# A change to a kernel

A Trainium2 kernel in raw Bass. Each change is traced through the code before it is run; then its result is given, and at the end why.

## The inputs

The reference program's inputs, by name, type and shape:

~~~text
x: float32 [32, 256, 256]
adj: float32 [32, 256, 256]
nodemask: float32 [32, 256]
L0_gnn_W: float32 [256, 512]
L1_gnn_W1: float32 [512, 256]
L1_gnn_b1: float32 [512]
L1_gnn_gamma: float32 [512]
L1_gnn_beta: float32 [512]
L1_gnn_W2: float32 [256, 512]
L1_gnn_b2: float32 [256]
L2_gnn_Wqk: float32 [256, 512]
L2_gnn_Wv: float32 [256, 256]
L3_gnn_Wv: float32 [256, 256]
L3_gnn_bv: float32 [256]
L3_gnn_aw: float32 [512, 1]
L3_gnn_ab: float32 [1]
L3_gnn_Wk: float32 [3, 256, 256]
L3_gnn_bk: float32 [3, 256]
~~~

## The kernel

This version passes the check below. Parts that the changes do not touch are left out, as marked.

~~~python
import math
import concourse.bass as bass
from concourse import mybir
from contextlib import ExitStack
F32 = mybir.dt.float32
F32R = mybir.dt.float32r
ALU = mybir.AluOpType
ACT = mybir.ActivationFunctionType
AX = mybir.AxisListType
P = 128
B, N, F = 32, 256, 256
KN = N // P
KF = F // P
H1 = 512
KH = H1 // P
NO = N + 2
RING = 4
MIN_SKEW, MAX_SKEW = -2, 3
EPS_DEG, EPS_LN, EPS_SUM = 1e-6, 1e-5, 1e-12
TINY = 1.2e-38
SLOPE = 0.2
NEWTON_A = 0.5 ** (1 / 3)
NEWTON_S = 1.5 / NEWTON_A
class Batch:
    def __init__(self, i, c):
        self.i, self.c = i, c
        self.is_first = isinstance(i, int) and c == 0
    def number(self):
        return self.i * RING + self.c
    def count(self, n, k):
        return self.i * (RING * n) + (self.c * n + k)
    def done(self):
        return self.count(1, 1)
    def before(self, d=0):
        return self.count(1, -d)
    def slot(self, ring):
        return self.c % ring
    def dma_done(self, ring):
        return self.i * (16 * RING // ring) + 16 * (self.c // ring + 1)
class Step:
    def __init__(self, sem, k, n):
        self.sem, self.k, self.n = sem, k, n
    def done(self, b):
        return b.count(self.n, self.k + 1)
def steps_of(eng, stages):
    def run(batch):
        for stage, skew in stages:
            b = batch(skew)
            if b:
                stage(b)
    head = MAX_SKEW + 1
    rounds = (B + MIN_SKEW - head) // RING
    for t in range(MIN_SKEW, head):
        run(lambda skew, t=t: Batch(0, t - skew) if t >= skew else None)
    with eng.Fori(0, rounds) as i:
        for u in range(RING):
            run(lambda skew, u=u: Batch(i, head + u - skew))
    for t in range(head + rounds * RING, B + MAX_SKEW):
        run(lambda skew, t=t: Batch(0, t - skew) if t - skew < B else None)
def resnorm_kernel(nc, at_d, xt_d, xm_d, w_l0_d, w1_d, w2_d, wqk_d, wv2_d, w3_d, wv3_d,
                   aw_d, cols_d, b2_d, bk_d, ab_d, ident_d, out_d):
    ctx = ExitStack()
    with ctx:
        def sb(name, shape, dt=F32):
            return ctx.enter_context(nc.sbuf_tensor(name, shape, dt))
        def sem(name):
            return ctx.enter_context(nc.semaphore(name))
        def sems(names):
            return [sem(n) for n in names.split()]
# ... lines 70 to 96 left out
        ht = sb("ht", [P, 2, KN, N], F32R)
        cnt, be0, be = sb("cnt", [P, KN]), sb("be0", [P, KN]), sb("be", [P, KN])
        wcol = sb("wcol", [P, KN, 2], F32R)
        dn, dpos, dmax, drec = sb("dn", [P, KN]), sb("dpos", [P, KN]), sb("dmax", [P, KN]), sb("drec", [P, KN])
        dnr = sb("dnr", [P, KN])
        dnb = sb("dnb", [P, KN, P])
        hb = sb("hb", [P, KN, N])
        hbh, hbl = sb("hbh", [P, KN, N], F32R), sb("hbl", [P, KN, N], F32R)
        x1 = sb("x1", [P, KN, F])
        nm1 = sb("nm1", [P, KN])
        ra0, ra1, ra2, ra3, rah = [sb(f"ra{n}", [P, KN]) for n in "0123h"]
        nt0, nt1, nt2, nt3, nth = [sb(f"nt{n}", [P, KN]) for n in "0123h"]
        nm0, nm2, nm3 = sb("nm0", [P, KN]), sb("nm2", [P, KN]), sb("nm3", [P, KN])
        x1h, x1l = sb("x1h", [P, KN, F], F32R), sb("x1l", [P, KN, F], F32R)
        sh, sl = sb("sh", [P, KN, N], F32R), sb("sl", [P, KN, N], F32R)
        sxh, sxl = sb("sxh", [P, KF, N], F32R), sb("sxl", [P, KF, N], F32R)
        r1 = sb("r1", [P, KH, N])
        r1h, r1l = sb("r1h", [P, KH, N], F32R), sb("r1l", [P, KH, N], F32R)
        sq = sb("sq", [P, KH, N])
        sq1 = sb("sq1", [P, N])
        mu1, mq1, var1, vc1 = sb("mu1", [P, KN]), sb("mq1", [P, KN]), sb("var1", [P, KN]), sb("vc1", [P, KN])
        lvh, rsh = sb("lvh", [P, KN]), sb("rsh", [P, KN])
        u = sb("u", [P, KN, F])
        uh, ul = sb("uh", [P, KN, F], F32R), sb("ul", [P, KN, F], F32R)
        t1 = sb("t1", [P, KN, F])
        bn1, mv1, lv1, rs1 = sb("bn1", [P, KN, 6]), sb("mv1", [P, KN, 2]), sb("lv1", [P, KN]), sb("rs1", [P, KN])
        x2 = sb("x2", [P, 2, KN, F])
# ... lines 124 to 133 left out
        x3 = sb("x3", [P, 2, KN, F])
        x3th, x3tl = sb("x3th", [P, KF, N], F32R), sb("x3tl", [P, KF, N], F32R)
# ... lines 136 to 147 left out
        def over(tile, k):
            return tile.rearrange("p a b -> p (a b)").rearrange("p (k f) -> p k f", k=k)
# ... lines 150 to 154 left out
        bank = [ctx.enter_context(nc.psum_tensor(f"bank{i}", [P, 512], F32)) for i in range(8)]
        A0, B0, A1, B1, A2, B2, A3, B3 = bank
        DN = A0[:, 264:264 + 2 * KN].rearrange("p (m c) -> p m c", c=2)
        def tiles(ps, n=KN, w=F):
            return ps[:, 0:n * w].rearrange("p (m f) -> p m f", f=w)
        def f(ap):
            return ap.bitcast(F32)
        def chain(name, n):
            s = sem(name)
            return [Step(s, k, n) for k in range(n)]
# ... lines 165 to 184 left out
        s_dnmm, s_dnb, s_dntr, s_hb, s_hbh = sems(
            "dn_done dnb_ready dnb_transposed hb_ready hbh_ready")
        s_hbl = sem("hbl_ready")
        s_smm, s_sh, s_sl, s_sxmm, s_sxh = sems(
            "s_done sh_ready sl_ready sx_done sxh_ready")
# ... lines 190 to 193 left out
        s_u, s_uh, s_ul, s_x1b, s_ymm = sems(
            "u_ready uh_ready ul_ready x1b_ready y_done")
        s_t1, s_x2, s_x2mh, s_x2ml = sems(
            "t1_ready x2_ready x2mh_ready x2ml_ready")
        s_x2tr, s_x2th, s_x2tl, s_qvmm, s_qv = sems(
            "x2_transposed x2th_ready x2tl_ready qv_done qv_ready")
        s_aggmm, s_w2, s_wb, s_wtr, s_esum = sems(
            "agg_done w_ready wb_ready w_transposed exps_ready")
        s_t2, s_x3 = sems(
            "t2_ready x3_ready")
        s_x3tr, s_x3th, s_x3tl, s_y2mm, s_y2h = sems(
            "x3_transposed x3th_ready x3tl_ready y2_done y2h_ready")
# ... lines 206 to 209 left out
        s_y01mm, s_y01, s_y0b, s_p2mm, s_z3 = sems(
            "y01_done y01_ready y0b_ready p2_done z3_ready")
        s_z3h, s_z3l, s_p1mm, s_r3, s_t3 = sems(
            "z3h_ready z3l_ready p1_done r3_ready t3_ready")
# ... lines 214 to 227 left out
        def mask_of(b, m):
            return xm[:, b.slot(RING), KN * F + m:KN * F + m + 1]
        def ready(eng, s, b):
            if isinstance(s, Step):
                eng.wait_ge(s.sem, s.done(b))
            else:
                eng.wait_ge(s, b.done())
        def reuse(eng, s, b):
            if not b.is_first:
                eng.wait_ge(s, b.before())
# ... lines 238 to 240 left out
        def _(sp):
            def load_at(b):
                sp.dma_start(at[:, b.slot(RING), :, :], at_d[b.number(), :, :, :]).then_inc(at_in[b.slot(RING)], 16)
            def load_xt(b):
                sp.dma_start(xt[:, b.slot(2), :, :], xt_d[b.number(), :, :, :]).then_inc(xt_in[b.slot(2)], 16)
            def load_xm(b):
                sp.dma_start(xm[:, b.slot(RING), :], xm_d[b.number(), :, :]).then_inc(xm_in[b.slot(RING)], 16)
            for dst, src in ((w0_raw, w_l0_d), (cols[:, :], cols_d), (w1_raw, w1_d), (w2_raw, w2_d),
                             (ident[:, :], ident_d), (wqk_raw, wqk_d),
# ... lines 250 to 253 left out
            def load_x(b):
                if not (isinstance(b.i, int) and b.c < 2):
                    sp.wait_ge(s_x0tl, b.before(1))
                load_xt(b)
                if not (isinstance(b.i, int) and b.c < RING):
                    sp.wait_ge(s_w2, b.before(RING - 1))
                    sp.wait_ge(s_x2ml, b.before(RING - 1))
                load_xm(b)
            def load_adj(b):
                if not (isinstance(b.i, int) and b.c < RING):
                    sp.wait_ge(s_al, b.before(RING - 1))
                load_at(b)
            def store(b):
                ready(sp, s_xo, b)
                sp.dma_start(out_d[b.number(), :, :, :], xo[:, b.slot(2), :, :]).then_inc(stored[b.slot(2)], 16)
            steps_of(sp, [(load_x, -2), (load_adj, -2), (store, 3)])
            for s in stored:
                sp.wait_ge(s, 16 * B // 2)
        @block.tensor
        def _(pe):
            def mm(out, lhs, rhs, start, stop):
                return nc.tensor.matmul(out, lhs, rhs, start=start, stop=stop)
            def product(out, lhs, rhs, k_tiles):
                for k in range(k_tiles):
                    (lh, ll), (rh, rl) = lhs(k), rhs(k)
                    mm(out, lh, rh, k == 0, False)
                    mm(out, lh, rl, False, False)
                    last = mm(out, ll, rh, False, k == k_tiles - 1)
                return last
            def cut(m):
                return slice(m * P, (m + 1) * P)
            def transposes(ps, src):
                for m in range(KN):
                    for k in range(KF):
                        last = nc.tensor.transpose(tiles(ps)[:, k, cut(m)], src[:, m, cut(k)], ident[:, :])
                return last
            def constants():
                pe.wait_ge(s_w, 16 * n_weights)
                for m in range(KF):
                    for k in range(KF):
                        last = mm(tiles(A2)[:, m, :], wqk_raw[:, k, cut(m)], wqk_raw[:, KF + k, :], k == 0, k == KF - 1)
                last.then_inc(c_m, 1)
                pe.wait_ge(c_g, 1)
                pe.wait_ge(s_memset, 1)
                for k in range(KH):
                    last = mm(A1[:, 0:F], ones[:, :], g_raw[:, k, :], k == 0, k == KH - 1)
                last.then_inc(c_mean, 1)
                pe.wait_ge(c_bcast, 1)
                for k in range(KH):
                    last = mm(B1[:, 0:F], beta_b[:, k, :], w2_raw[:, k, :], k == 0, k == KH - 1)
                last.then_inc(c_c2, 1)
                for m in range(KF):
                    for k in range(KF):
                        last = mm(A3[:, 2 * m:2 * m + 2], wv3_raw[:, k, cut(m)], aw_raw[:, k, :], k == 0, k == KF - 1)
                last.then_inc(c_u, 1)
                for k in range(KF):
                    last = mm(B3[:, 0:2], bv_b[:, k, :], aw_raw[:, k, :], k == 0, k == KF - 1)
                last.then_inc(c_e, 1)
            def l0_y(b):
                ready(pe, s_x0tl, b)
                ready(pe, s_x0th, b)
                reuse(pe, s_r0, b)
                reuse(pe, s_hb, b)
                for m, ps in enumerate((A0, B0)):
                    last = product(ps[:, :], lambda k: (x0th[:, k, cut(m)], x0tl[:, k, cut(m)]),
                                   lambda k: (w0h[:, k, :], w0l[:, k, :]), KF)
                    last.then_inc(s_y0mm, 1)
            def l0_az(b):
                s = b.slot(RING)
                ready(pe, s_zl, b)
                ready(pe, s_atl, b)
                ready(pe, s_ath, b)
                for m, ps in enumerate((A0, B0)):
                    last = product(ps[:, 0:NO], lambda k: (ath[:, s, k, cut(m)], atl[:, s, k, cut(m)]),
                                   lambda k: (zh[:, k, :], zl[:, k, :]), KN)
                last.then_inc(s_azmm, 1)
            def l0_dn(b):
                h = b.slot(2)
                ready(pe, s_zl, b)
# ... lines 333 to 337 left out
                last.then_inc(s_dnmm, 1)
            def l0_dn_rows(b):
                ready(pe, s_dnb, b)
                ready(pe, s_r0, b)
                for m in range(KN):
                    last = nc.tensor.transpose(B0[:, cut(m)], dnb[:, m, :], ident[:, :])
                last.then_inc(s_dntr, 1)
            def l1_s(b):
                h = b.slot(2)
                ready(pe, s_hbl, b)
                ready(pe, s_hbh, b)
                ready(pe, s_ht, b)
                reuse(pe, s_t1, b)
                for m in range(KN):
                    for k in range(KN):
                        mm(tiles(A1)[:, m, :], ht[:, h, k, cut(m)], hbh[:, k, :], k == 0, False)
                        last = mm(tiles(A1)[:, m, :], ht[:, h, k, cut(m)], hbl[:, k, :], False, k == KN - 1)
                last.then_inc(s_smm, 1)
            def l1_sx(b):
                ready(pe, s_sl, b)
                ready(pe, s_sh, b)
                ready(pe, s_x1l, b)
                ready(pe, s_x1h, b)
                reuse(pe, s_u, b)
                for m in range(KF):
                    last = product(tiles(B1)[:, m, :], lambda k: (x1h[:, k, cut(m)], x1l[:, k, cut(m)]),
                                   lambda k: (sh[:, k, :], sl[:, k, :]), KN)
                last.then_inc(s_sxmm, 1)
            def l1_r(b):
                ready(pe, s_sxl, b)
                ready(pe, s_sxh, b)
                for m in range(KH):
                    last = product(tiles((A1, B1)[m // 2])[:, m % 2, :],
                                   lambda k: (w1h[:, k, cut(m)], w1l[:, k, cut(m)]),
                                   lambda k: (sxh[:, k, :], sxl[:, k, :]), KF)
                    if m % 2:
                        last.then_inc(s_rmm, 1)
            def l1_v(b):
                ready(pe, s_r1l2, b)
                ready(pe, s_r1l, b)
                for m, ps in enumerate((A1, B1)):
                    product(ps[:, 0:NO], lambda k: (r1h[:, k, cut(m)], r1l[:, k, cut(m)]),
                            lambda k: (gh[:, k, :], gl[:, k, :]), KH)
                ready(pe, s_sq1, b)
                for m, ps in enumerate((A1, B1)):
                    last = mm(ps[:, NO:NO + 1], sq1[:, cut(m)], ones[:, 0:1], True, True)
                last.then_inc(s_vmm, 1)
            def l1_y(b):
                ready(pe, s_ul, b)
                ready(pe, s_uh, b)
                for m in range(KN):
                    last = product(tiles(A1)[:, m, :], lambda k: (sh[:, k, cut(m)], sl[:, k, cut(m)]),
                                   lambda k: (uh[:, k, :], ul[:, k, :]), KN)
                last.then_inc(s_ymm, 1)
            def l2_tr(b):
                ready(pe, s_x2, b)
                reuse(pe, s_esum, b)
                transposes(A2, x2[:, b.slot(2), :, :]).then_inc(s_x2tr, 1)
            def l2_qv(b):
                ready(pe, s_x2tl, b)
                ready(pe, s_x2th, b)
                reuse(pe, s_w2, b)
                for m, ps in enumerate((B2, A2)):
                    last = product(ps[:, :], lambda k: (x2th[:, k, cut(m)], x2tl[:, k, cut(m)]),
                                   lambda k: (w2h[:, k, :], w2l[:, k, :]), KF)
                    last.then_inc(s_qvmm, 1)
            def l2_agg(b):
                s = b.slot(RING)
                ready(pe, s_x2ml, b)
                ready(pe, s_x2mh, b)
                ready(pe, s_qv, b)
                for m in range(KN):
                    last = product(tiles(B2)[:, m, :], lambda k: (ath[:, s, k, cut(m)], atl[:, s, k, cut(m)]),
                                   lambda k: (x2mh[:, k, :], x2ml[:, k, :]), KN)
                last.then_inc(s_aggmm, 1)
            def l2_w_rows(b):
                ready(pe, s_wb, b)
                for m in range(KN):
                    last = nc.tensor.transpose(A2[:, cut(m)], wb[:, m, :], ident[:, :])
                last.then_inc(s_wtr, 1)
            def l3_tr(b):
                ready(pe, s_x3, b)
                reuse(pe, s_r3, b)
                transposes(A3, x3[:, b.slot(2), :, :]).then_inc(s_x3tr, 1)
            def l3_y2(b):
                ready(pe, s_x3tl, b)
                ready(pe, s_x3th, b)
                reuse(pe, s_z3, b)
                for m, ps in enumerate((B3, A3)):
                    last = product(ps[:, 0:NO], lambda k: (x3th[:, k, cut(m)], x3tl[:, k, cut(m)]),
                                   lambda k: (w3h[:, k, 2 * F:3 * F + 2], w3l[:, k, 2 * F:3 * F + 2]), KF)
                    last.then_inc(s_y2mm, 1)
            def l3_si_rows(b):
                ready(pe, s_sib, b)
                ready(pe, s_y2l, b)
                for m in range(KN):
                    last = nc.tensor.transpose(B3[:, cut(m)], sib[:, m, :], ident[:, :])
                last.then_inc(s_sitr, 1)
            def l3_y01(b):
                ready(pe, s_y2l, b)
                ready(pe, s_ez, b)
                for m, ps in enumerate((A3, B3)):
                    last = product(ps[:, :], lambda k: (x3th[:, k, cut(m)], x3tl[:, k, cut(m)]),
                                   lambda k: (w3h[:, k, 0:2 * F], w3l[:, k, 0:2 * F]), KF)
                    last.then_inc(s_y01mm, 1)
# ... lines 443 to 447 left out
                for m, ps in enumerate((A3, B3)):
                    last = product(ps[:, 0:NO], lambda k: (alh[:, k, cut(m)], all_[:, k, cut(m)]),
                                   lambda k: (y2h[:, k, :], y2l[:, k, :]), KN)
                last.then_inc(s_p2mm, 1)
            def l3_p1(b):
                ready(pe, s_z3l, b)
                ready(pe, s_z3h, b)
                for m in range(KN):
                    last = product(tiles(A3)[:, m, :], lambda k: (alh[:, k, cut(m)], all_[:, k, cut(m)]),
                                   lambda k: (z3h[:, k, :], z3l[:, k, :]), KN)
                last.then_inc(s_p1mm, 1)
            stages = [
                (l0_y, 0), (l1_s, 1), (l3_tr, 3), (l2_tr, 2), (l1_sx, 1), (l3_y2, 3), (l2_qv, 2),
                (l3_si_rows, 3), (l2_agg, 2), (l1_r, 1), (l0_dn, 0), (l0_az, 0), (l3_y01, 3),
                (l2_w_rows, 2), (l3_p2, 3), (l0_dn_rows, 0), (l1_v, 1), (l3_p1, 3), (l1_y, 1),
            ]
            pe.wait_ge(c_wready, 1)
            constants()
            pe.wait_ge(c_const, 1)
            steps_of(pe, stages)
        @block.scalar
        def _(act):
            def copy(out, src, **kw):
                return nc.scalar.activation(out, src, ACT.Identity, **kw)
            def rstd_guess(lv, ra, mv, s_mv, s_lv, s_ra, b):
                ready(act, s_mv, b)
                nc.scalar.activation(lv[:, :], mv, ACT.Ln, bias=eps_ln[:, 0:1]).then_inc(s_lv.sem, 1)
                ready(act, s_lv, b)
                nc.scalar.activation(ra[:, :], lv[:, :], ACT.Exp, scale=-0.5,
                                     bias=ln_a[:, 0:1]).then_inc(s_ra.sem, 1)
            def normalise(t, rs, nm, out, s_nm, s_out, b):
                ready(act, s_nm, b)
                for m in range(KN):
                    last = copy(out[:, m, :], t[:, m, :], bias=nm[:, m:m + 1], scale=rs[:, m:m + 1])
                last.then_inc(s_out, 1)
            def constants():
                act.wait_ge(s_w, 16 * n_weights)
                copy(w0h[:, :, :], w0_raw)
                copy(w1h[:, :, :], w1_raw).then_inc(c_act, 1)
                act.wait_ge(c_gc, 1)
                copy(gh[:, :, 0:F], g_raw[:, :, :]).then_inc(c_act, 1)
                act.wait_ge(c_l2, 1)
                copy(w2h[:, :, :], l2_raw[:, :, :]).then_inc(c_act, 1)
                act.wait_ge(c_u3, 1)
                copy(w3h[:, :, :], w3_raw[:, :, :]).then_inc(c_act, 1)
            def l0_split_x(b):
                act.wait_ge(xt_in[b.slot(2)], b.dma_done(2))
                reuse_c = Batch(b.i, b.c)
                if not reuse_c.is_first:
                    act.wait_ge(s_y0mm, b.count(KN, 0))
                copy(x0th[:, :, :], xt[:, b.slot(2), :, :]).then_inc(s_x0th, 1)
            def l0_split_at(b):
                s = b.slot(RING)
                act.wait_ge(at_in[s], b.dma_done(RING))
                copy(ath[:, s, :, :], at[:, s, :, :]).then_inc(s_ath, 1)
            def l0_z(b):
                for m, ps in enumerate((A0, B0)):
                    act.wait_ge(s_y0mm, b.count(KN, m + 1))
                    if m == 0:
                        reuse(act, s_azmm, b)
                        reuse(act, s_x1, b)
                    copy(zh[:, m, 0:F], ps[:, F:2 * F])
                    copy(t0[:, m, :], ps[:, 0:F]).then_inc(s_zh, 1)
            def l0_rstd(b):
                rstd_guess(lv0, ra0, mv0[:, :, 1], s_mv0, s_lv0, s_ra0, b)
            def l0_x1(b):
                reuse(act, s_x1b, b)
                reuse(act, s_x1l, b)
                normalise(t0, rs0, nm0, x1, s_nm0, s_x1, b)
            def l0_x1h(b):
                ready(act, s_x1, b)
                reuse(act, s_sxmm, b)
                copy(x1h[:, :, :], x1[:, :, :]).then_inc(s_x1h, 1)
            def l0_hbh(b):
                ready(act, s_hb, b)
                reuse(act, s_smm, b)
                copy(hbh[:, :, :], hb[:, :, :]).then_inc(s_hbh, 1)
            def l1_sh(b):
                ready(act, s_smm, b)
                reuse(act, s_ymm, b)
                copy(sh[:, :, :], tiles(A1)).then_inc(s_sh, 1)
            def l1_sxh(b):
                ready(act, s_sxmm, b)
                act.wait_ge(s_rmm, b.count(2, 0)) if not b.is_first else None
                copy(sxh[:, :, :], tiles(B1)).then_inc(s_sxh, 1)
            def l1_r1(b):
                reuse(act, s_r1l, b)
                reuse(act, s_r1l2, b)
                for m in range(KH):
                    if m % 2 == 0:
                        act.wait_ge(s_rmm, b.count(2, m // 2 + 1))
                    last = nc.scalar.activation(r1[:, m, :], tiles((A1, B1)[m // 2])[:, m % 2, :], ACT.Relu,
                                                bias=b1c[:, m:m + 1])
                    if m % 2:
                        last.then_inc(s_r1, 1)
            def l1_sq(b):
                reuse(act, s_sq1, b)
                for m in range(2):
                    act.wait_ge(s_r1, b.count(2, m + 1))
                    c = slice(2 * m, 2 * m + 2)
                    last = nc.scalar.activation(sq[:, c, :], r1[:, c, :], ACT.Square)
                last.then_inc(s_sq, 1)
            def l1_r1h(b):
                reuse(act, s_vmm, b)
                for m in range(2):
                    act.wait_ge(s_r1, b.count(2, m + 1))
                    copy(r1h[:, 2 * m:2 * m + 2, :], r1[:, 2 * m:2 * m + 2, :]).then_inc(s_r1h2, 1)
            def l1_hidden_rstd(b):
                rstd_guess(lvh, rah, vc1[:, :], s_vc, s_lvh, s_rah, b)
            def l1_uh(b):
                ready(act, s_u, b)
                reuse(act, s_ymm, b)
                copy(uh[:, :, :], u[:, :, :]).then_inc(s_uh, 1)
            def l1_rstd(b):
                rstd_guess(lv1, ra1, mv1[:, :, 1], s_mv1, s_lv1, s_ra1, b)
            def l1_x2(b):
                normalise(t1, rs1, nm1, x2[:, b.slot(2), :, :], s_nm1, s_x2, b)
            def l1_x2mh(b):
                ready(act, s_x2, b)
                reuse(act, s_aggmm, b)
                for m in range(KN):
                    last = copy(x2mh[:, m, :], x2[:, b.slot(2), m, :], scale=mask_of(b, m))
                last.then_inc(s_x2mh, 1)
            def l2_x2th(b):
                ready(act, s_x2tr, b)
                if not b.is_first:
                    act.wait_ge(s_qvmm, b.count(KN, 0))
                copy(x2th[:, :, :], tiles(A2)).then_inc(s_x2th, 1)
            def l2_qv(b):
                reuse(act, s_x3, b)
                for m, ps in enumerate((B2, A2)):
                    act.wait_ge(s_qvmm, b.count(KN, m + 1))
                    last = copy(qv[:, m, :], ps[:, :])
                last.then_inc(s_qv, 1)
            def l2_exp(b):
                ready(act, s_nmx, b)
                nc.scalar.activation(ew[:, :], wdot[:, :], ACT.Exp, bias=nmx[:, 0:1])
                nc.scalar.activation(ejunk[:, :], A2[:, 0:N], ACT.Exp, bias=nmx[:, 0:1],
                                     accum_out=esum[:, 0:1]).then_inc(s_esum, 1)
            def l2_rstd(b):
                rstd_guess(lv2, ra2, mv2[:, :, 1], s_mv2, s_lv2, s_ra2, b)
            def l2_x3(b):
                normalise(t2, rs2, nm2, x3[:, b.slot(2), :, :], s_nm2, s_x3, b)
            def l3_x3th(b):
                ready(act, s_x3tr, b)
                if not b.is_first:
                    act.wait_ge(s_y01mm, b.count(KN, 0))
                copy(x3th[:, :, :], tiles(A3)).then_inc(s_x3th, 1)
            def l3_y2h(b):
                reuse(act, s_p2mm, b)
                for m, ps in enumerate((B3, A3)):
                    act.wait_ge(s_y2mm, b.count(KN, m + 1))
                    last = copy(y2h[:, m, 0:F], ps[:, 0:F])
                last.then_inc(s_y2h, 1)
            def l3_ez(b):
                ready(act, s_sitr, b)
                reuse(act, s_all, b)
                for m in range(KN):
                    last = copy(al[:, m, :], B3[:, 0:N], bias=sj[:, m:m + 1])
                last.then_inc(s_ez, 1)
            def l3_exp(b):
                ready(act, s_el, b)
                nc.scalar.activation(al[:, :, :], al[:, :, :], ACT.Exp).then_inc(s_ee, 1)
            def l3_alh(b):
                ready(act, s_al, b)
                reuse(act, s_p1mm, b)
                copy(alh[:, :, :], al[:, :, :]).then_inc(s_alh, 1)
            def l3_y01(b):
                reuse(act, s_z3l, b)
                reuse(act, s_xo, b)
                for m, ps in enumerate((A3, B3)):
                    act.wait_ge(s_y01mm, b.count(KN, m + 1))
                    last = copy(y01[:, m, :], ps[:, :])
                last.then_inc(s_y01, 1)
            def l3_z3h(b):
                ready(act, s_z3, b)
                reuse(act, s_p1mm, b)
                copy(z3h[:, :, :], z3).then_inc(s_z3h, 1)
            def l3_rstd(b):
                rstd_guess(lv3, ra3, mv3[:, :, 1], s_mv3, s_lv3, s_ra3, b)
            def l3_out(b):
                if not (isinstance(b.i, int) and b.c < 2):
                    act.wait_ge(stored[b.slot(2)], b.dma_done(2) - 16)
                normalise(t3, rs3, nm3, xo[:, b.slot(2), :, :], s_nm3, s_xo, b)
            stages = [
                (l0_split_at, 0), (l0_z, 0), (l1_sh, 1), (l3_x3th, 3), (l2_x2th, 2), (l1_sxh, 1), (l3_y2h, 3), (l3_ez, 3), (l2_qv, 2), (l3_exp, 3), (l3_alh, 3), (l1_r1, 1), (l1_r1h, 1), (l1_sq, 1), (l2_exp, 2), (l0_rstd, 0), (l0_x1, 0), (l3_y01, 3), (l2_rstd, 2), (l2_x3, 2), (l0_x1h, 0), (l3_z3h, 3), (l1_hidden_rstd, 1), (l0_hbh, 0), (l0_split_x, -1), (l1_uh, 1), (l3_rstd, 3), (l3_out, 3), (l1_rstd, 1), (l1_x2, 1), (l1_x2mh, 1),
            ]
            nc.scalar.preload_act_table_set("natural_log_exp_and_others")
            constants()
            steps_of(act, stages)
        @block.vector
        def _(dve):
            v = nc.vector
            def row_stats(t, bn, mv, s_t, s_bn, s_mv, b):
                ready(dve, s_t, b)
                for m in range(KN):
                    last = v.bn_stats(bn[:, m, :], t[:, m, :])
                last.then_inc(s_bn.sem, 1)
                dve.wait_ge(s_memset, 1)
                ready(dve, s_bn, b)
                for m in range(KN):
                    last = v.bn_aggr(mv[:, m, :], bn[:, m, :])
                last.then_inc(s_mv.sem, 1)
            def rstd(var, ra, rs, nt, s_ra, s_na, s_nb, s_rs, b):
                ready(dve, s_ra, b)
                v.scalar_tensor_tensor(nt[:, :], var, EPS_LN, ra[:, :], ALU.add, ALU.mult).then_inc(s_na.sem, 1)
                ready(dve, s_na, b)
                v.tensor_tensor(nt[:, :], nt[:, :], ra[:, :], ALU.mult).then_inc(s_nb.sem, 1)
                ready(dve, s_nb, b)
                v.scalar_tensor_tensor(rs[:, :], nt[:, :], NEWTON_S, ra[:, :], ALU.subtract, ALU.mult,
                                       reverse0=True).then_inc(s_rs.sem, 1)
            def shift(mv, rs, nm, s_rs, s_nm, b):
                ready(dve, s_rs, b)
                v.scalar_tensor_tensor(nm[:, :], mv[:, :, 0], -1.0, rs[:, :], ALU.mult, ALU.mult).then_inc(s_nm.sem, 1)
            def low(out, whole, high):
                return v.tensor_tensor(out, whole, f(high), ALU.subtract)
            def constants():
                v.memset(ones[:, :], 1.0)
                v.memset(ln_a[:, :], math.log(NEWTON_A))
                v.memset(eps_ln[:, :], EPS_LN).then_inc(s_memset, 1)
                for t, val in ((zh, 1.0), (zl, 0.0), (y2h, 1.0), (y2l, 0.0), (gh, 1.0), (gl, 0.0)):
                    v.memset(f(t[:, :, F:NO]), val)
                dve.wait_ge(s_w, 16 * n_weights)
                for k in range(KH):
                    last = v.tensor_scalar(g_raw[:, k, :], w2_raw[:, k, :], gammac[:, k:k + 1], None, ALU.mult)
                last.then_inc(c_g, 1)
                dve.wait_ge(s_memset, 1)
                for k in range(KH):
                    v.tensor_scalar(beta_b[:, k, :], ones[:, :], betac[:, k:k + 1], None, ALU.mult)
                for k in range(KF):
                    last = v.tensor_scalar(bv_b[:, k, :], ones[:, :], bvc[:, k:k + 1], None, ALU.mult)
                last.then_inc(c_bcast, 1)
                dve.wait_ge(c_act, 1)
                low(w0l[:, :, :], w0_raw, w0h[:, :, :]).then_inc(c_wready, 1)
                low(w1l[:, :, :], w1_raw, w1h[:, :, :])
                dve.wait_ge(c_m, 1)
                v.tensor_scalar(l2_raw[:, :, 0:F], tiles(A2), float(F) ** -0.5, None, ALU.mult).then_inc(c_l2, 1)
                dve.wait_ge(c_mean, 1)
                v.tensor_scalar(g_mean, A1[:, 0:F], 1.0 / H1, None, ALU.mult).then_inc(c_dve, 1)
                dve.wait_ge(c_dve, 1)
                dve.wait_ge(c_g, 1)
                for k in range(KH):
                    last = v.tensor_tensor(g_raw[:, k, :], g_raw[:, k, :], g_mean, ALU.subtract)
                last.then_inc(c_gc, 1)
                dve.wait_ge(c_c2, 1)
                v.tensor_copy(c2[:, :], B1[:, 0:F])
                dve.wait_ge(c_u, 1)
                for m in range(KF):
                    last = v.tensor_copy(w3_raw[:, m, 3 * F:3 * F + 2], A3[:, 2 * m:2 * m + 2])
                last.then_inc(c_u3, 1)
                dve.wait_ge(c_e, 1)
                v.tensor_copy(e_const[:, :], B3[:, 0:2])
                v.tensor_scalar(b2_half[:, :], b2_half[:, :], 0.5, None, ALU.mult)
                v.tensor_tensor(bk_sum[:, :], bk_raw[:, 0, :], bk_raw[:, 1, :], ALU.add).then_inc(c_dve, 1)
                dve.wait_ge(c_dve, 2)
                v.tensor_tensor(e_bias[:, :], e_const[:, 0:1], e_const[:, 1:2], ALU.add)
                v.tensor_tensor(bk_sum[:, :], bk_sum[:, :], bk_raw[:, 2, :], ALU.add).then_inc(c_dve, 1)
                dve.wait_ge(c_dve, 3)
                v.tensor_tensor(e_bias[:, :], e_bias[:, :], ab_b[:, :], ALU.add)
                dve.wait_ge(c_act, 2)
                low(gl[:, :, 0:F], g_raw[:, :, :], gh[:, :, 0:F])
                dve.wait_ge(c_act, 3)
                dve.wait_ge(c_l2, 1)
                low(w2l[:, :, :], l2_raw[:, :, :], w2h[:, :, :])
                dve.wait_ge(c_act, 4)
                dve.wait_ge(c_u3, 1)
                low(w3l[:, :, :], w3_raw[:, :, :], w3h[:, :, :]).then_inc(c_const, 1)
            def l0_h(b):
                s, h = b.slot(RING), b.slot(2)
                dve.wait_ge(at_in[s], b.dma_done(RING))
# ... lines 718 to 724 left out
                v.reciprocal(be[:, :], be0[:, :]).then_inc(s_be.sem, 1)
            def l0_zl(b):
                for m, ps in enumerate((A0, B0)):
                    dve.wait_ge(s_zh, b.count(KN, m + 1))
                    last = low(zl[:, m, 0:F], ps[:, F:2 * F], zh[:, m, 0:F])
                last.then_inc(s_zl, 1)
            def l0_t(b):
                ready(dve, s_dnmm, b)
                ready(dve, s_azmm, b)
# ... lines 734 to 746 left out
                v.scalar_tensor_tensor(t0[:, :, :], t0[:, :, :], 0.0,
                                       xm[:, s, 0:KN * F].rearrange("p (m f) -> p m f", f=F),
                                       ALU.max, ALU.add).then_inc(s_t0, 1)
            def l0_stats(b):
                row_stats(t0, bn0, mv0, s_t0, s_bn0, s_mv0, b)
            def l0_shift(b):
                rstd(mv0[:, :, 1], ra0, rs0, nt0, s_ra0, s_na0, s_nb0, s_rs0, b)
                shift(mv0, rs0, nm0, s_rs0, s_nm0, b)
            def l0_dn(b):
                ready(dve, s_dnmm, b)
                ready(dve, s_azmm, b)
# ... lines 758 to 765 left out
                ready(dve, s_dnr, b)
                v.tensor_copy(dnb[:, :, :], dnr[:, :].unsqueeze(2).to_broadcast([P, KN, P])).then_inc(s_dnb, 1)
            def l0_hb(b):
                ready(dve, s_dntr, b)
                ready(dve, s_be, b)
                h = b.slot(2)
                for k in range(KN):
                    last = v.scalar_tensor_tensor(hb[:, k, :], f(ht[:, h, k, :]), be[:, k:k + 1], B0[:, 0:N],
                                                  ALU.mult, ALU.mult)
                last.then_inc(s_hb, 1)
            def l1_sl(b):
                ready(dve, s_sh, b)
                low(sl[:, :, :], tiles(A1), sh[:, :, :]).then_inc(s_sl, 1)
            def l1_sxl(b):
                ready(dve, s_sxh, b)
                low(sxl[:, :, :], tiles(B1), sxh[:, :, :]).then_inc(s_sxl, 1)
            def l1_r1l(b):
                dve.wait_ge(s_r1h2, b.count(2, 2))
                low(r1l[:, 2:4, :], r1[:, 2:4, :], r1h[:, 2:4, :]).then_inc(s_r1l, 1)
            def l1_hidden_var(b):
                ready(dve, s_vmm, b)
                for m, ps in enumerate((A1, B1)):
                    last = v.tensor_scalar(mu1[:, m:m + 1], ps[:, F:F + 1], 1.0 / H1, None, ALU.mult)
                last.then_inc(s_mu.sem, 1)
                ready(dve, s_mu, b)
# ... lines 791 to 797 left out
                v.tensor_scalar(vc1[:, :], var1[:, :], 0.0, None, ALU.max).then_inc(s_vc.sem, 1)
            def l1_u(b):
                rstd(vc1[:, :], rah, rsh, nth, s_rah, s_nah, s_nbh, s_rsh, b)
                ready(dve, s_rsh, b)
                for m, ps in enumerate((A1, B1)):
                    last = v.scalar_tensor_tensor(u[:, m, :], ps[:, 0:F], rsh[:, m:m + 1], c2[:, :],
                                                  ALU.mult, ALU.add)
                last.then_inc(s_u, 1)
            def l1_t(b):
                ready(dve, s_ymm, b)
                ready(dve, s_x1b, b)
                v.scalar_tensor_tensor(t1[:, :, :], t1[:, :, :], 2.0, tiles(A1), ALU.mult, ALU.add).then_inc(s_t1, 1)
            def l1_stats(b):
                row_stats(t1, bn1, mv1, s_t1, s_bn1, s_mv1, b)
            def l1_shift(b):
                rstd(mv1[:, :, 1], ra1, rs1, nt1, s_ra1, s_na1, s_nb1, s_rs1, b)
                shift(mv1, rs1, nm1, s_rs1, s_nm1, b)
            def l1_x2ml(b):
                ready(dve, s_x2mh, b)
                for m in range(KN):
                    last = v.scalar_tensor_tensor(x2ml[:, m, :], x2[:, b.slot(2), m, :], mask_of(b, m),
                                                  f(x2mh[:, m, :]), ALU.mult, ALU.subtract)
                last.then_inc(s_x2ml, 1)
            def l2_x2tl(b):
                ready(dve, s_x2th, b)
                low(x2tl[:, :, :], tiles(A2), x2th[:, :, :]).then_inc(s_x2tl, 1)
            def l2_w(b):
                ready(dve, s_aggmm, b)
                ready(dve, s_qv, b)
                for m in range(KN):
                    last = v.scalar_tensor_tensor(qv[:, m, 0:F], tiles(B2)[:, m, :], mask_of(b, m), qv[:, m, 0:F],
                                                  ALU.mult, ALU.mult, accum_out=wdot[:, m:m + 1])
                last.then_inc(s_w2, 1)
                ready(dve, s_w2, b)
                v.tensor_copy(wb[:, :, :], wdot[:, :].unsqueeze(2).to_broadcast([P, KN, P])).then_inc(s_wb, 1)
            def l2_max(b):
                ready(dve, s_wtr, b)
                v.tensor_reduce(mx[:, :], A2[:, 0:N], AX.X, ALU.max).then_inc(s_mx.sem, 1)
                ready(dve, s_mx, b)
                v.tensor_scalar(nmx[:, :], mx[:, :], -1.0, None, ALU.mult).then_inc(s_nmx.sem, 1)
            def l2_t(b):
                ready(dve, s_esum, b)
                v.reciprocal(ercp[:, :], esum[:, :]).then_inc(s_ercp.sem, 1)
                ready(dve, s_ercp, b)
                v.tensor_scalar(aw[:, :], ew[:, :], ercp[:, 0:1], None, ALU.mult).then_inc(s_a.sem, 1)
                ready(dve, s_a, b)
                for m in range(KN):
                    last = v.scalar_tensor_tensor(t2[:, m, :], t2[:, m, :], aw[:, m:m + 1],
                                                  x2[:, b.slot(2), m, :], ALU.mult, ALU.add)
                last.then_inc(s_t2, 1)
            def l2_stats(b):
                row_stats(t2, bn2, mv2, s_t2, s_bn2, s_mv2, b)
            def l2_shift(b):
                rstd(mv2[:, :, 1], ra2, rs2, nt2, s_ra2, s_na2, s_nb2, s_rs2, b)
                shift(mv2, rs2, nm2, s_rs2, s_nm2, b)
            def l3_x3tl(b):
                ready(dve, s_x3th, b)
                low(x3tl[:, :, :], tiles(A3), x3th[:, :, :]).then_inc(s_x3tl, 1)
            def l3_y2l(b):
                ready(dve, s_y2h, b)
                reuse(dve, s_ez, b)
                for m, ps in enumerate((B3, A3)):
                    v.tensor_scalar(sj[:, m:m + 1], ps[:, F:F + 1], e_bias[:, 0:1], None, ALU.add)
                    last = v.tensor_copy(sib[:, m, :], ps[:, F + 1:F + 2].to_broadcast([P, P]))
                last.then_inc(s_sib, 1)
                for m, ps in enumerate((B3, A3)):
                    last = low(y2l[:, m, 0:F], ps[:, 0:F], y2h[:, m, 0:F])
                last.then_inc(s_y2l, 1)
            def l3_leaky(b):
                ready(dve, s_ez, b)
                v.scalar_tensor_tensor(al[:, :, :], al[:, :, :], SLOPE, al[:, :, :], ALU.mult, ALU.max).then_inc(s_el, 1)
            def l3_z3(b):
                ready(dve, s_p2mm, b)
                for m, ps in enumerate((A3, B3)):
# ... lines 872 to 876 left out
                for m, ps in enumerate((A3, B3)):
                    last = v.scalar_tensor_tensor(z3[:, m, :], ps[:, 0:F], rrec[:, m:m + 1], z3[:, m, :],
                                                  ALU.mult, ALU.add)
                last.then_inc(s_z3, 1)
            def l3_t(b):
                ready(dve, s_p1mm, b)
                ready(dve, s_y0b, b)
                for m in range(KN):
                    last = v.scalar_tensor_tensor(t3[:, m, :], tiles(A3)[:, m, :], rrec[:, m:m + 1], t3[:, m, :],
                                                  ALU.mult, ALU.add)
                last.then_inc(s_r3, 1)
                ready(dve, s_r3, b)
                v.scalar_tensor_tensor(t3, t3, 0.0, x3[:, b.slot(2), :, :],
                                       ALU.max, ALU.add).then_inc(s_t3, 1)
            def l3_stats(b):
                row_stats(t3, bn3, mv3, s_t3, s_bn3, s_mv3, b)
            def l3_shift(b):
                rstd(mv3[:, :, 1], ra3, rs3, nt3, s_ra3, s_na3, s_nb3, s_rs3, b)
                shift(mv3, rs3, nm3, s_rs3, s_nm3, b)
            stages = [
                (l0_h, 0), (l0_zl, 0), (l1_sl, 1), (l3_x3tl, 3), (l2_x2tl, 2), (l1_sxl, 1), (l3_y2l, 3), (l3_leaky, 3), (l2_w, 2), (l1_r1l, 1), (l2_max, 2), (l0_t, 0), (l0_stats, 0), (l2_t, 2), (l2_stats, 2), (l0_dn, 0), (l0_shift, 0), (l2_shift, 2), (l3_z3, 3), (l0_hb, 0), (l1_hidden_var, 1), (l1_u, 1), (l3_t, 3), (l3_stats, 3), (l3_shift, 3), (l1_t, 1), (l1_stats, 1), (l1_shift, 1), (l1_x2ml, 1),
            ]
            constants()
            steps_of(dve, stages)
        @block.gpsimd
        def _(pool):
            g = nc.gpsimd
            def l0_split_at(b):
                s = b.slot(RING)
                ready(pool, s_ath, b)
                g.tensor_tensor(atl[:, s, :, :], at[:, s, :, :], f(ath[:, s, :, :]), ALU.subtract).then_inc(s_atl, 1)
                ready(pool, s_atl, b)
                reuse(pool, s_dnmm, b)
                first, first_l = at[:, s, :, 0:1], f(atl[:, s, :, 0:1])
                g.tensor_tensor(wcol[:, :, 0:1], first, first_l, ALU.subtract)
                g.tensor_tensor(wcol[:, :, 1:2], first, f(ath[:, s, :, 0:1]), ALU.subtract).then_inc(s_wcol, 1)
            def low(out, whole, high):
                return g.tensor_tensor(out, whole, f(high), ALU.subtract)
            def l0_hbl(b):
                ready(pool, s_hbh, b)
                low(hbl[:, :, :], hb[:, :, :], hbh[:, :, :]).then_inc(s_hbl, 1)
            def l0_split_x(b):
                ready(pool, s_x0th, b)
                low(x0tl[:, :, :], xt[:, b.slot(2), :, :], x0th[:, :, :]).then_inc(s_x0tl, 1)
            def l0_x1l(b):
                ready(pool, s_x1h, b)
                low(x1l[:, :, :], x1[:, :, :], x1h[:, :, :]).then_inc(s_x1l, 1)
            def l1_r1l(b):
                pool.wait_ge(s_r1h2, b.count(2, 1))
                low(r1l[:, 0:2, :], r1[:, 0:2, :], r1h[:, 0:2, :]).then_inc(s_r1l2, 1)
            def l1_ul(b):
                ready(pool, s_uh, b)
                low(ul[:, :, :], u[:, :, :], uh[:, :, :]).then_inc(s_ul, 1)
            def l3_alpha(b):
                ready(pool, s_ee, b)
                g.tensor_tensor(al[:, :, :], al[:, :, :], at[:, b.slot(RING), :, :], ALU.mult).then_inc(s_al, 1)
            def l3_all(b):
                ready(pool, s_alh, b)
                low(all_[:, :, :], al[:, :, :], alh[:, :, :]).then_inc(s_all, 1)
            def l3_z3l(b):
                ready(pool, s_z3h, b)
                low(z3l[:, :, :], z3, z3h[:, :, :]).then_inc(s_z3l, 1)
            def l1_x1b(b):
                ready(pool, s_x1, b)
                reuse(pool, s_x2, b)
                g.tensor_tensor(t1[:, :, :], x1[:, :, :], b2_half[:, :].unsqueeze(1).to_broadcast([P, KN, F]), ALU.add).then_inc(s_x1b, 1)
            def l1_sumsq(b):
                ready(pool, s_sq, b)
                g.tensor_tensor(sq[:, 0:2, :], sq[:, 0:2, :], sq[:, 2:4, :], ALU.add).then_inc(s_sq2, 1)
                ready(pool, s_sq2, b)
                reuse(pool, s_vmm, b)
                g.tensor_tensor(sq1[:, :], sq[:, 0, :], sq[:, 1, :], ALU.add).then_inc(s_sq1, 1)
            def l3_y0b(b):
                ready(pool, s_y01, b)
                g.tensor_tensor(t3, t3, bk_sum[:, :].unsqueeze(1).to_broadcast([P, KN, F]), ALU.add).then_inc(s_y0b, 1)
# ... lines 952 to 956 left out
def kernel(x, adj, nodemask, L0_gnn_W, L1_gnn_W1, L1_gnn_b1, L1_gnn_gamma, L1_gnn_beta, L1_gnn_W2, L1_gnn_b2,
# ... lines 958 to 961 left out
    def rows(a):
        a = np.asarray(a)
        k = a.shape[-2] // P
        a = a.reshape(a.shape[:-2] + (k, P, a.shape[-1]))
        return np.ascontiguousarray(np.moveaxis(a, -3, -2))
    def column(a):
        return np.ascontiguousarray(np.asarray(a).reshape(-1, P).T)
# ... lines 969 to 992 left out
    args = [nc.dram_tensor(k, a.shape, mybir.dt.from_np(a.dtype), kind="ExternalInput").ap() for k, a in arrays.items()]
    args.append(nc.dram_tensor("out", (B, P, KN, F), F32, kind="ExternalOutput").ap())
# ... lines 995 to 999 left out
~~~

## The check

Each version is built for the chip and then run in the instruction-level simulator with its race detector on. The run must end, and the outputs must be finite and agree with the reference within bounds. A version can fail by a data race, a semaphore race, a deadlock, NaN or inf, wrong values, a read of memory that it has not written, or a refusal by the build. The simulator fills memory that was never written with NaN and refuses most reads of bytes that still belong to an earlier tile. The race detector takes semaphore waits and drains, with what follows from them, as order. Queue order serves between TensorE's matmuls and transposes, except in the row-tile case below; on another engine it does not order a compute instruction's write after an earlier compute instruction's read, whatever the distance. It also counts as data races, when nothing orders them, two engines on one PSUM bank and 32-partition quadrant, reads included; two matmuls from different row tiles of one tiling mode into one bank and quadrant; and two Pool instructions in which different Q7 cores both read or both write the same 16 partitions, the cores being counted from each operand's start partition. A wait on an engine's compute instruction covers its earlier compute instructions. Most reads of SBUF or PSUM bytes last written under another tensor's name are refused, padding included.

## Change 1, to the kernel above

~~~diff
--- before.py
+++ after.py
@@ -108,7 +108,7 @@
         nt0, nt1, nt2, nt3, nth = [sb(f"nt{n}", [P, KN]) for n in "0123h"]
         nm0, nm2, nm3 = sb("nm0", [P, KN]), sb("nm2", [P, KN]), sb("nm3", [P, KN])
         x1h, x1l = sb("x1h", [P, KN, F], F32R), sb("x1l", [P, KN, F], F32R)
-        sh, sl = sb("sh", [P, KN, N], F32R), sb("sl", [P, KN, N], F32R)
+        sh, sl = sb("sh", [P, 2, KN, N], F32R), sb("sl", [P, 2, KN, N], F32R)
         sxh, sxl = sb("sxh", [P, KF, N], F32R), sb("sxl", [P, KF, N], F32R)
         r1 = sb("r1", [P, KH, N])
         r1h, r1l = sb("r1h", [P, KH, N], F32R), sb("r1l", [P, KH, N], F32R)
@@ -313,7 +313,7 @@
                 ready(pe, s_x0tl, b)
                 ready(pe, s_x0th, b)
                 reuse(pe, s_r0, b)
-                reuse(pe, s_hb, b)
+                reuse(pe, s_sl, b)
                 for m, ps in enumerate((A0, B0)):
                     last = product(ps[:, :], lambda k: (x0th[:, k, cut(m)], x0tl[:, k, cut(m)]),
                                    lambda k: (w0h[:, k, :], w0l[:, k, :]), KF)
@@ -347,13 +347,13 @@
                 ready(pe, s_hbl, b)
                 ready(pe, s_hbh, b)
                 ready(pe, s_ht, b)
-                reuse(pe, s_t1, b)
                 for m in range(KN):
                     for k in range(KN):
-                        mm(tiles(A1)[:, m, :], ht[:, h, k, cut(m)], hbh[:, k, :], k == 0, False)
-                        last = mm(tiles(A1)[:, m, :], ht[:, h, k, cut(m)], hbl[:, k, :], False, k == KN - 1)
+                        mm(tiles(B0)[:, m, :], ht[:, h, k, cut(m)], hbh[:, k, :], k == 0, False)
+                        last = mm(tiles(B0)[:, m, :], ht[:, h, k, cut(m)], hbl[:, k, :], False, k == KN - 1)
                 last.then_inc(s_smm, 1)
             def l1_sx(b):
+                h = b.slot(2)
                 ready(pe, s_sl, b)
                 ready(pe, s_sh, b)
                 ready(pe, s_x1l, b)
@@ -361,11 +361,12 @@
                 reuse(pe, s_u, b)
                 for m in range(KF):
                     last = product(tiles(B1)[:, m, :], lambda k: (x1h[:, k, cut(m)], x1l[:, k, cut(m)]),
-                                   lambda k: (sh[:, k, :], sl[:, k, :]), KN)
+                                   lambda k: (sh[:, h, k, :], sl[:, h, k, :]), KN)
                 last.then_inc(s_sxmm, 1)
             def l1_r(b):
                 ready(pe, s_sxl, b)
                 ready(pe, s_sxh, b)
+                reuse(pe, s_t1, b)
                 for m in range(KH):
                     last = product(tiles((A1, B1)[m // 2])[:, m % 2, :],
                                    lambda k: (w1h[:, k, cut(m)], w1l[:, k, cut(m)]),
@@ -383,10 +384,11 @@
                     last = mm(ps[:, NO:NO + 1], sq1[:, cut(m)], ones[:, 0:1], True, True)
                 last.then_inc(s_vmm, 1)
             def l1_y(b):
+                h = b.slot(2)
                 ready(pe, s_ul, b)
                 ready(pe, s_uh, b)
                 for m in range(KN):
-                    last = product(tiles(A1)[:, m, :], lambda k: (sh[:, k, cut(m)], sl[:, k, cut(m)]),
+                    last = product(tiles(A1)[:, m, :], lambda k: (sh[:, h, k, cut(m)], sl[:, h, k, cut(m)]),
                                    lambda k: (uh[:, k, :], ul[:, k, :]), KN)
                 last.then_inc(s_ymm, 1)
             def l2_tr(b):
@@ -396,7 +398,7 @@
             def l2_qv(b):
                 ready(pe, s_x2tl, b)
                 ready(pe, s_x2th, b)
-                reuse(pe, s_w2, b)
+                reuse(pe, s_x3tl, b)
                 for m, ps in enumerate((B2, A2)):
                     last = product(ps[:, :], lambda k: (x2th[:, k, cut(m)], x2tl[:, k, cut(m)]),
                                    lambda k: (w2h[:, k, :], w2l[:, k, :]), KF)
@@ -417,12 +419,11 @@
                 last.then_inc(s_wtr, 1)
             def l3_tr(b):
                 ready(pe, s_x3, b)
-                reuse(pe, s_r3, b)
-                transposes(A3, x3[:, b.slot(2), :, :]).then_inc(s_x3tr, 1)
+                transposes(B2, x3[:, b.slot(2), :, :]).then_inc(s_x3tr, 1)
             def l3_y2(b):
                 ready(pe, s_x3tl, b)
                 ready(pe, s_x3th, b)
-                reuse(pe, s_z3, b)
+                reuse(pe, s_r3, b)
                 for m, ps in enumerate((B3, A3)):
                     last = product(ps[:, 0:NO], lambda k: (x3th[:, k, cut(m)], x3tl[:, k, cut(m)]),
                                    lambda k: (w3h[:, k, 2 * F:3 * F + 2], w3l[:, k, 2 * F:3 * F + 2]), KF)
@@ -457,7 +458,7 @@
                                    lambda k: (z3h[:, k, :], z3l[:, k, :]), KN)
                 last.then_inc(s_p1mm, 1)
             stages = [
-                (l0_y, 0), (l1_s, 1), (l3_tr, 3), (l2_tr, 2), (l1_sx, 1), (l3_y2, 3), (l2_qv, 2),
+                (l1_s, 1), (l0_y, 0), (l3_tr, 3), (l2_tr, 2), (l1_sx, 1), (l3_y2, 3), (l2_qv, 2),
                 (l3_si_rows, 3), (l2_agg, 2), (l1_r, 1), (l0_dn, 0), (l0_az, 0), (l3_y01, 3),
                 (l2_w_rows, 2), (l3_p2, 3), (l0_dn_rows, 0), (l1_v, 1), (l3_p1, 3), (l1_y, 1),
             ]
@@ -524,8 +525,9 @@
                 copy(hbh[:, :, :], hb[:, :, :]).then_inc(s_hbh, 1)
             def l1_sh(b):
                 ready(act, s_smm, b)
-                reuse(act, s_ymm, b)
-                copy(sh[:, :, :], tiles(A1)).then_inc(s_sh, 1)
+                if not (isinstance(b.i, int) and b.c < 2):
+                    act.wait_ge(s_ymm, b.before(1))
+                copy(sh[:, b.slot(2), :, :], tiles(B0)).then_inc(s_sh, 1)
             def l1_sxh(b):
                 ready(act, s_sxmm, b)
                 act.wait_ge(s_rmm, b.count(2, 0)) if not b.is_first else None
@@ -592,7 +594,7 @@
                 ready(act, s_x3tr, b)
                 if not b.is_first:
                     act.wait_ge(s_y01mm, b.count(KN, 0))
-                copy(x3th[:, :, :], tiles(A3)).then_inc(s_x3th, 1)
+                copy(x3th[:, :, :], tiles(B2)).then_inc(s_x3th, 1)
             def l3_y2h(b):
                 reuse(act, s_p2mm, b)
                 for m, ps in enumerate((B3, A3)):
@@ -630,7 +632,7 @@
                     act.wait_ge(stored[b.slot(2)], b.dma_done(2) - 16)
                 normalise(t3, rs3, nm3, xo[:, b.slot(2), :, :], s_nm3, s_xo, b)
             stages = [
-                (l0_split_at, 0), (l0_z, 0), (l1_sh, 1), (l3_x3th, 3), (l2_x2th, 2), (l1_sxh, 1), (l3_y2h, 3), (l3_ez, 3), (l2_qv, 2), (l3_exp, 3), (l3_alh, 3), (l1_r1, 1), (l1_r1h, 1), (l1_sq, 1), (l2_exp, 2), (l0_rstd, 0), (l0_x1, 0), (l3_y01, 3), (l2_rstd, 2), (l2_x3, 2), (l0_x1h, 0), (l3_z3h, 3), (l1_hidden_rstd, 1), (l0_hbh, 0), (l0_split_x, -1), (l1_uh, 1), (l3_rstd, 3), (l3_out, 3), (l1_rstd, 1), (l1_x2, 1), (l1_x2mh, 1),
+                (l0_split_at, 0), (l1_sh, 1), (l0_z, 0), (l3_x3th, 3), (l2_x2th, 2), (l1_sxh, 1), (l3_y2h, 3), (l3_ez, 3), (l2_qv, 2), (l3_exp, 3), (l3_alh, 3), (l1_r1, 1), (l1_r1h, 1), (l1_sq, 1), (l2_exp, 2), (l0_rstd, 0), (l0_x1, 0), (l3_y01, 3), (l2_rstd, 2), (l2_x3, 2), (l0_x1h, 0), (l3_z3h, 3), (l1_hidden_rstd, 1), (l0_hbh, 0), (l0_split_x, -1), (l1_uh, 1), (l3_rstd, 3), (l3_out, 3), (l1_rstd, 1), (l1_x2, 1), (l1_x2mh, 1),
             ]
             nc.scalar.preload_act_table_set("natural_log_exp_and_others")
             constants()
@@ -643,8 +645,9 @@
                 for m in range(KN):
                     last = v.bn_stats(bn[:, m, :], t[:, m, :])
                 last.then_inc(s_bn.sem, 1)
+                bn_done = s_bn.done(b)
                 dve.wait_ge(s_memset, 1)
-                ready(dve, s_bn, b)
+                dve.wait_ge(s_bn.sem, bn_done)
                 for m in range(KN):
                     last = v.bn_aggr(mv[:, m, :], bn[:, m, :])
                 last.then_inc(s_mv.sem, 1)
@@ -775,7 +778,7 @@
                 last.then_inc(s_hb, 1)
             def l1_sl(b):
                 ready(dve, s_sh, b)
-                low(sl[:, :, :], tiles(A1), sh[:, :, :]).then_inc(s_sl, 1)
+                low(sl[:, b.slot(2), :, :], tiles(B0), sh[:, b.slot(2), :, :]).then_inc(s_sl, 1)
             def l1_sxl(b):
                 ready(dve, s_sxh, b)
                 low(sxl[:, :, :], tiles(B1), sxh[:, :, :]).then_inc(s_sxl, 1)
@@ -852,7 +855,7 @@
                 shift(mv2, rs2, nm2, s_rs2, s_nm2, b)
             def l3_x3tl(b):
                 ready(dve, s_x3th, b)
-                low(x3tl[:, :, :], tiles(A3), x3th[:, :, :]).then_inc(s_x3tl, 1)
+                low(x3tl[:, :, :], tiles(B2), x3th[:, :, :]).then_inc(s_x3tl, 1)
             def l3_y2l(b):
                 ready(dve, s_y2h, b)
                 reuse(dve, s_ez, b)
@@ -894,7 +897,7 @@
                 rstd(mv3[:, :, 1], ra3, rs3, nt3, s_ra3, s_na3, s_nb3, s_rs3, b)
                 shift(mv3, rs3, nm3, s_rs3, s_nm3, b)
             stages = [
-                (l0_h, 0), (l0_zl, 0), (l1_sl, 1), (l3_x3tl, 3), (l2_x2tl, 2), (l1_sxl, 1), (l3_y2l, 3), (l3_leaky, 3), (l2_w, 2), (l1_r1l, 1), (l2_max, 2), (l0_t, 0), (l0_stats, 0), (l2_t, 2), (l2_stats, 2), (l0_dn, 0), (l0_shift, 0), (l2_shift, 2), (l3_z3, 3), (l0_hb, 0), (l1_hidden_var, 1), (l1_u, 1), (l3_t, 3), (l3_stats, 3), (l3_shift, 3), (l1_t, 1), (l1_stats, 1), (l1_shift, 1), (l1_x2ml, 1),
+                (l0_h, 0), (l1_sl, 1), (l0_zl, 0), (l3_x3tl, 3), (l2_x2tl, 2), (l1_sxl, 1), (l3_y2l, 3), (l3_leaky, 3), (l2_w, 2), (l1_r1l, 1), (l2_max, 2), (l0_t, 0), (l0_stats, 0), (l2_t, 2), (l2_stats, 2), (l0_dn, 0), (l0_shift, 0), (l2_shift, 2), (l3_z3, 3), (l0_hb, 0), (l1_hidden_var, 1), (l1_u, 1), (l3_t, 3), (l3_stats, 3), (l3_shift, 3), (l1_t, 1), (l1_stats, 1), (l1_shift, 1), (l1_x2ml, 1),
             ]
             constants()
             steps_of(dve, stages)
~~~

### Trace

1. The hunks, in order.
   - `sh` and `sl` become `[P, 2, KN, N]`, F32R, adding 2 KiB each per partition.
   - `l0_y` (A0, B0): the wait on `s_hb` becomes one on `s_sl`.
   - `l1_s` targets B0 instead of A1 and loses its `s_t1` wait.
   - `l1_sx` and `l1_y` read `sh`/`sl` at slot h; `l1_r` gains the `s_t1` wait.
   - `l2_qv` (B2, A2): `s_w2` becomes `s_x3tl`.
   - `l3_tr` targets B2 instead of A3 and loses `s_r3`; `l3_y2` (B3, A3) trades `s_z3` for `s_r3`.
   - The PE list puts `l1_s` before `l0_y`.
   - `l1_sh` reads B0, writes slot c%2, and waits `s_ymm` at `before(1)`; `l3_x3th` reads B2. The ACT list puts `l1_sh` before `l0_z`.
   - `row_stats` precomputes `bn_done`.
   - `l1_sl` reads B0 and writes a slot; `l3_x3tl` reads B2. The DVE list puts `l1_sl` before `l0_zl`.

2. Space and shapes. Growth is 4 KiB per partition; the total cannot be formed because declarations are left out. `sh[:, h, k, cut(m)]` is [128,128], `sh[:, h, k, :]` is [128,256], and `sh[:, b.slot(2), :, :]` is [128,2,256], matching `tiles(B0)`. `b.slot(2)` is a Python number even inside `Fori`, since `c` is one. Every printed use of `sh` and `sl` carries the slot: `l1_sx`, `l1_y`, `l1_sh`, `l1_sl`. The subtraction on Vector has one PSUM input, which the Trainium skill allows.

3. Slot reuse. The rounds are t=-2..3, then 6 loop rounds covering 4..27, then 28..34. `l1_sh` has skew 1. Batches 0 and 1 skip the wait and fill slots 0 and 1. Batch 2 waits `s_ymm >= before(1) = 1`, so batch 0's `l1_y` is done. Batch 3, the loop's first, has c=3 at i=0: 4·0+(3-1)=2, so batch 1 is done. Batch 31 waits 30, which is batches 0..29. Does this also cover `l1_sx` of the same old batch? It precedes `l1_y` on PE, and the check says a wait covers earlier instructions. `sl` follows through `ready(dve, s_sh, b)`, so its slot is free too.

4. B0 before `l1_s(n-1)` in round n. Last contents are the transposed `dnb` rows, read by `l0_hb(n-1)`. `ready(pe, s_hbh, b)` follows ACT's `ready(act, s_hb, b)`, so the Vector read is over. Earlier B0 readers: `l0_zl` is covered by Vector order before `l0_hb`, and so is `l0_t`; ACT's copies in `l0_z` raised `s_zh`, which `l0_zl` awaited. Lines in `l0_t` and `l0_dn` are left out, but both stand before `l0_hb` in the Vector list. No reader remains open.

5. B0 after `l1_s(n-1)`. Readers are `l1_sh` and `l1_sl`. Can `l0_y(n)` overwrite them? `reuse(pe, s_sl, b)` waits `before()` = n, meaning `l1_sl` of batches 0..n-1 done; `l1_sl` itself waited `s_sh`. For n=1 the value is 1, raised by batch 0 in the same round. For n=31 it is 31. The wait stands ahead of both A0 and B0 writes. The dropped `s_hb` wait also protected the A0 read of `DN` by `l0_dn(n-1)`: `l1_sl(n-1)` comes a round later on the same Vector queue, so `s_sl` covers it.

6. Does the new wait make a cycle? PE round n: `l1_s(n-1)`, then `l0_y(n)`. ACT: `l0_split_at(n)`, `l1_sh(n-1)`, `l0_z(n)`. Vector: `l0_h(n)`, `l1_sl(n-1)`, `l0_zl(n)`. `l0_z(n)`, the first thing needing `l0_y(n)`, follows `l1_sh(n-1)` on ACT; `l0_zl(n)` follows `l1_sl(n-1)`. `hbh(n-1)` comes from round n-1 on ACT, after `l0_hb(n-1)`. The left-out part of `l0_h` and Pool's list cannot be checked here. `l0_split_x(n+1)` still waits `s_y0mm` of batch n, later in ACT's round. On the printed lines the chain runs forward.

7. A1 without the wait in `l1_s`. Writers are now `l1_r`, `l1_v`, `l1_y`. `l1_r(b)` has `reuse(pe, s_t1, b)` before its loop; for b=1 it waits 1, after `l1_t(0)` read A1. That read follows `l1_u` and `l1_hidden_var` in the queue, and `l1_r1`'s ACT reads fed `l1_v`'s waits. Batch 0 skips it; A1's constant use ended before `c_const`, through Vector's `c_mean` work. `l1_t(b-1)` is in the preceding Vector round, so this wait is met. `l1_sx` on B1 keeps `s_u`.

8. B2 under `l3_tr(n)`, round n+3. Previous contents are `l2_agg(n)`, read by `l2_w(n)`. Is `s_x3(n)` enough? `s_x3` follows ACT's wait on `s_nm2`, raised by Vector's `l2_shift(n)`, behind `l2_w(n)` in round n+2. ACT's `qv` reads preceded `l2_agg(n)` through `s_qv`. Yes. The transpose writes `tiles(B2)`, 512 fp32, one bank; `x3` and `ident` are the same operands as before.

9. B2 after it: `l3_x3th(n)` then `l3_x3tl(n)` read it; `l2_qv(n+1)` waits `s_x3tl >= n+1`, which is batch n. Batch 1 waits 1 in round 3; batch 31 waits 31 in round 33. The former `s_w2` wait is implied, as `l2_w(n)` precedes `l3_x3tl(n)` on Vector. In PE order `l3_y2(n)` already waits `s_x3tl(n)` before `l2_qv(n+1)`, so no new cycle arises.

10. A3 and B3 under `l3_y2(n)`. `reuse(pe, s_r3, b)` covers `l3_t(n-1)`'s A3 read, and `l3_z3(n-1)`, which precedes it on Vector, for B3. ACT's reads in `l3_y01` feed `s_y01`; `l3_t` waits `s_y0b`, which Pool raised after `s_y01`. `l3_p2` is partly left out, but this path suffices. `l3_tr` losing `s_r3` leaves `x3th` guarded by `s_y01mm` at `count(KN, 0)`, and `x3tl` follows through `s_x3th`.

11. `row_stats`: `bn_done` is the same expression `ready` would form, and `s_bn` is a `Step`. The awaited value is unchanged, and both waits still precede `bn_aggr`.

12. Accumulation in B0: per m, the group opens with start at k==0 and ends at k==1 before the next m starts. The Trainium skill says a first matmul clears bits, not data, over the bank, so finished m=0 sums stay. The interleaving hazard does not arise. Later `l0_y` opens with start as well.

13. Weighing: no fault appears. The riskiest access is `l0_y(n)` overwriting B0 while `l1_sh`/`l1_sl` of batch n-1 read it; `reuse(pe, s_sl, b)` closes it. Remaining doubt is the unseen space total and left-out lines. The forecast is a pass.

Verdict before the run: it passes the check (chance of passing: 91 in 100).

### Result

The version passed the check.

## Why change 1 passed

A near version deadlocked:

~~~text
DeadlockException: Deadlock detected!
simulate(): machine quiescent with 42 timeline(s) still parked — deadlock:
  core 0 I-306: parked on SemWait { wait: SyncWait { sync_type: semaphore, id: 151, ant_name: Some("sl_ready"), wait_mode: sem_ge_imm, wait_value: Some(1), wait_reg: None }, receive_overhead_ns: 29 }
  core 0 I-3284: parked on SemWait { wait: SyncWait { sync_type: semaphore, id: 134, ant_name: Some("y0_done"), wait_mode: sem_ge_imm, wait_value: Some(3), wait_reg: None }, receive_overhead_ns: 4 }
[cut]
~~~

From that version to this one:

~~~diff
--- before.py
+++ after.py
@@ -459,5 +459,5 @@
                 last.then_inc(s_p1mm, 1)
             stages = [
-                (l0_y, 0), (l1_s, 1), (l3_tr, 3), (l2_tr, 2), (l1_sx, 1), (l3_y2, 3), (l2_qv, 2),
+                (l1_s, 1), (l0_y, 0), (l3_tr, 3), (l2_tr, 2), (l1_sx, 1), (l3_y2, 3), (l2_qv, 2),
                 (l3_si_rows, 3), (l2_agg, 2), (l1_r, 1), (l0_dn, 0), (l0_az, 0), (l3_y01, 3),
                 (l2_w_rows, 2), (l3_p2, 3), (l0_dn_rows, 0), (l1_v, 1), (l3_p1, 3), (l1_y, 1),
@@ -633,5 +633,5 @@
                 normalise(t3, rs3, nm3, xo[:, b.slot(2), :, :], s_nm3, s_xo, b)
             stages = [
-                (l0_split_at, 0), (l0_z, 0), (l1_sh, 1), (l3_x3th, 3), (l2_x2th, 2), (l1_sxh, 1), (l3_y2h, 3), (l3_ez, 3), (l2_qv, 2), (l3_exp, 3), (l3_alh, 3), (l1_r1, 1), (l1_r1h, 1), (l1_sq, 1), (l2_exp, 2), (l0_rstd, 0), (l0_x1, 0), (l3_y01, 3), (l2_rstd, 2), (l2_x3, 2), (l0_x1h, 0), (l3_z3h, 3), (l1_hidden_rstd, 1), (l0_hbh, 0), (l0_split_x, -1), (l1_uh, 1), (l3_rstd, 3), (l3_out, 3), (l1_rstd, 1), (l1_x2, 1), (l1_x2mh, 1),
+                (l0_split_at, 0), (l1_sh, 1), (l0_z, 0), (l3_x3th, 3), (l2_x2th, 2), (l1_sxh, 1), (l3_y2h, 3), (l3_ez, 3), (l2_qv, 2), (l3_exp, 3), (l3_alh, 3), (l1_r1, 1), (l1_r1h, 1), (l1_sq, 1), (l2_exp, 2), (l0_rstd, 0), (l0_x1, 0), (l3_y01, 3), (l2_rstd, 2), (l2_x3, 2), (l0_x1h, 0), (l3_z3h, 3), (l1_hidden_rstd, 1), (l0_hbh, 0), (l0_split_x, -1), (l1_uh, 1), (l3_rstd, 3), (l3_out, 3), (l1_rstd, 1), (l1_x2, 1), (l1_x2mh, 1),
             ]
             nc.scalar.preload_act_table_set("natural_log_exp_and_others")
@@ -898,5 +898,5 @@
                 shift(mv3, rs3, nm3, s_rs3, s_nm3, b)
             stages = [
-                (l0_h, 0), (l0_zl, 0), (l1_sl, 1), (l3_x3tl, 3), (l2_x2tl, 2), (l1_sxl, 1), (l3_y2l, 3), (l3_leaky, 3), (l2_w, 2), (l1_r1l, 1), (l2_max, 2), (l0_t, 0), (l0_stats, 0), (l2_t, 2), (l2_stats, 2), (l0_dn, 0), (l0_shift, 0), (l2_shift, 2), (l3_z3, 3), (l0_hb, 0), (l1_hidden_var, 1), (l1_u, 1), (l3_t, 3), (l3_stats, 3), (l3_shift, 3), (l1_t, 1), (l1_stats, 1), (l1_shift, 1), (l1_x2ml, 1),
+                (l0_h, 0), (l1_sl, 1), (l0_zl, 0), (l3_x3tl, 3), (l2_x2tl, 2), (l1_sxl, 1), (l3_y2l, 3), (l3_leaky, 3), (l2_w, 2), (l1_r1l, 1), (l2_max, 2), (l0_t, 0), (l0_stats, 0), (l2_t, 2), (l2_stats, 2), (l0_dn, 0), (l0_shift, 0), (l2_shift, 2), (l3_z3, 3), (l0_hb, 0), (l1_hidden_var, 1), (l1_u, 1), (l3_t, 3), (l3_stats, 3), (l3_shift, 3), (l1_t, 1), (l1_stats, 1), (l1_shift, 1), (l1_x2ml, 1),
             ]
             constants()
~~~

The change lets `l1_s` write B0, the bank that `l0_y` of the next batch fills, so `l0_y(1)` must wait until `l1_sh(0)` and `l1_sl(0)` have read it. `reuse(pe, s_sl, b)` gives that wait: for batch 1, `s_sl >= 1`. The wait can only be met if everything that leads to `l1_sl(0)` stands ahead of whatever depends on `l0_y(1)`, on every in-order queue.

This version places `(l1_s, 1)` before `(l0_y, 0)` on PE, `(l1_sh, 1)` before `(l0_z, 0)` on ACT and `(l1_sl, 1)` before `(l0_zl, 0)` on Vector.

The near version had the reverse order on all three. Its message shows `sl_ready` awaited at 1, which fits `l0_y(1)`, with `l1_s(0)` queued behind it. It also shows `y0_done` awaited at 3, which is `b.count(KN, m + 1)` = 2 + 1 for batch 1, m = 0, likely `l0_z(1)`.

By the code, correcting the PE list alone would leave a cycle: `l1_sh(0)` behind `l0_z(1)` on ACT, and `l1_sl(0)` behind `l0_zl(1)` on Vector. Such partial versions were not run. The rule comes from the code: a wait must not stand ahead, on its own queue or through another's, of the work that meets it.

On a chip. No chip run of this version is shown, and a pass in the simulator leaves that open.

The trace in hindsight. The forecast was right. Step 6 decided it: it ordered PE, ACT and Vector for round n and showed that each l1 stage precedes the l0 stage needing `l0_y(n)`, which rules out the cycle the near version ran into. Step 5 supplied the wait values, 1 for batch 1 and 31 for batch 31, and both recount correctly. Steps 4, 6 and 10 touched left-out lines in `l0_t`, `l0_dn`, `l0_h`, Pool's stage list and `l3_p2`, and said so. The pass settles, for the simulator, the doubts about space and about those unseen lines.

To carry over. When a PSUM bank is moved between pipeline stages and a reuse wait is pointed at a later consumer, check in every engine's stage list that the work raising that semaphore stands ahead of the wait and of whatever depends on it.
